# A change to a kernel

A Trainium2 kernel in raw Bass. Each change is traced through the code before it is run; then its result is given, and at the end why.

## The inputs

From the reference program:

~~~python
kernel_name = 'mk_gnn_preln_d4_gnn_r32_db1a64'
~~~

The reference program's inputs, by name, type and shape:

~~~text
x: float32 [3125, 256]
src: int32 [53125]
dst: int32 [53125]
edge_attr_3: float32 [53125, 3]
edge_type_3: int32 [53125]
edge_weight: float32 [53125]
node_type_4: int32 [3125]
L0_gnn_W: float32 [256, 256]
L0_gnn_b: float32 [256]
L0_gnn_W1: float32 [256, 256]
L0_gnn_b1: float32 [256]
L0_gnn_W2: float32 [256, 256]
L0_gnn_b2: float32 [256]
L1_gnn_W: float32 [256, 256]
L1_gnn_b: float32 [256]
L2_gnn_W_Q: float32 [3, 4, 8, 32, 32]
L2_gnn_W_K: float32 [3, 4, 8, 32, 32]
L2_gnn_W_V: float32 [3, 4, 8, 32, 32]
L2_gnn_W_E: float32 [3, 3, 8, 32, 32]
L2_gnn_mu: float32 [3, 8, 3]
L2_gnn_Wo: float32 [3, 256, 256]
L2_gnn_bo: float32 [3, 256]
L2_gnn_ln1_g: float32 [3, 256]
L2_gnn_ln1_b: float32 [3, 256]
L2_gnn_ln2_g: float32 [3, 256]
L2_gnn_ln2_b: float32 [3, 256]
L2_gnn_w1: float32 [3, 256, 1024]
L2_gnn_b1: float32 [3, 1024]
L2_gnn_w2: float32 [3, 1024, 256]
L2_gnn_b2: float32 [3, 256]
L2_gnn_out_g: float32 [256]
L2_gnn_out_b: float32 [256]
L3_gnn_W: float32 [256, 256]
L3_gnn_a_src: float32 [8, 32]
L3_gnn_a_dst: float32 [8, 32]
L3_gnn_edge_W: float32 [256, 3]
L3_gnn_edge_b: float32 [256]
L3_gnn_bias: float32 [256]
~~~

## The kernel

This version passes the check below. Parts that the changes do not touch are left out, as marked.

~~~python
import concourse.bass as bass
from concourse import mybir
from contextlib import ExitStack
F32 = mybir.dt.float32
I32 = mybir.dt.int32
U8 = mybir.dt.uint8
ALU = mybir.AluOpType
ACT = mybir.ActivationFunctionType
AX = mybir.AxisListType
P = 128
N = 3125
NB = 25
NP = NB * P
D = 256
H = 8
HD = D // H
# ... lines 17 to 25 left out
KT = 4
# ... lines 27 to 29 left out
U = 5
WT = 16
WP, WQ, WG = WT // 2, WT // 4, NT // WT
# ... lines 33 to 36 left out
SRC, DST = 0, 1
assert NPR % (2 * GP) == 0 and NB % U == 0 and T % 22 == 0 and NT % WT == 0 and NT % 4 == 0 and CH <= P
def wait(eng, sem, value):
    if isinstance(value, int) and value <= 0:
        return
    eng.wait_ge(sem, value)
    if not isinstance(value, int):
        eng.nop(nofuse=True)
def at(tensor, index):
    if isinstance(index, int):
        return tensor[:, index, :]
    return tensor[:, bass.ds(index, 1), :].rearrange("p a b -> p (a b)")
def spread(ap, axis, count):
    shape = list(ap.shape)
    shape.insert(axis, count)
    return ap.unsqueeze(axis).broadcast_to(shape)
def load_blocks(nc, engine, c, first, count):
    _, blocks = nc.values_load_multi_w_load_instructions(
        c.block_i[0:1, bass.ds(first + GP, count)], engines=[engine], min_val=0, max_val=NB - 1,
        skip_runtime_bounds_check_because="the table of blocks holds none above NB - 1")
    return blocks
class Stage:
# ... lines 59 to 70 left out
    def sb(self, name, shape, dt=F32):
        return self.stack.enter_context(self.nc.sbuf_tensor(f"{self.name}_{name}", shape, dt))
    def ps(self, name, shape, dt=F32):
        return self.stack.enter_context(self.nc.psum_tensor(f"{self.name}_{name}", shape, dt))
    def sem(self, name):
        self.sems.append(self.stack.enter_context(self.nc.semaphore(f"{self.name}_{name}")))
        return self.sems[-1]
# ... lines 78 to 81 left out
        filled, counted, made = st.sem("filled"), st.sem("counted"), st.sem("made")
        count_i, turns_i = st.sb("count_i", [P, P], I32), st.sb("turns_i", [P, NPR], I32)
        part_i, eighth_i = st.sb("part_i", [P, 1], I32), st.sb("eighth_i", [P, 1], I32)
        part, eighth, within = (st.sb(x, [P, 1]) for x in ("part", "eighth", "within"))
        split = st.sem("split")
        block = st.block()
        @block.gpsimd
        def _(pool):
            pool.memset(c.ident[:, :], 0.0).then_inc(filled, 1)
            pool.memset(c.ones[:, :], 1.0).then_inc(filled, 1)
            pool.memset(c.blank[:, :], 0.0)
            pool.iota(count_i[:, :], pattern=[[1, P]], base=0, channel_multiplier=0)
            pool.iota(turns_i[:, :], pattern=[[1, NPR]], base=0, channel_multiplier=0)
            pool.iota(part_i[:, :], pattern=[[1, 1]], base=0, channel_multiplier=1).then_inc(counted, 1)
            pool.wait_ge(filled, 2)
            pool.affine_select(out=c.ident[:, :], in_=c.ident[:, :], compare_op=ALU.not_equal, fill=1.0, base=0,
                               pattern=[[-1, P]], channel_multiplier=1)
# ... lines 99 to 120 left out
        cleared, landed, packed, counted, summed, stored = (
            st.sem(x) for x in ("cleared", "landed", "packed", "counted", "summed", "stored"))
        block = st.block()
        whole = E // T
        cut = whole // 16 * 16
# ... lines 126 to 163 left out
        def _(pe):
            pe.wait_ge(counted, NB + 1)
            pe.matmul(total[:, :], c.ones[:, :], less[:, :], start=True, stop=True).then_inc(summed, 1)
def pair_tables(st, c):
    size, size_i, nothing = st.sb("size", [P, NB]), st.sb("size_i", [P, NB], I32), st.sb("nil", [P, NB])
    offset, step = st.sb("offset", [P, NB + 1]), st.sb("step", [P, NB + 1])
    reached, stepped = st.sb("reached", [P, NPR, NB + 1]), st.sb("stepped", [P, NPR, NB + 1])
    start = st.sb("start", [P, NPR])
    done, tables_ready = st.sem("done"), st.sem("tables_ready")
    def steps(dve):
        count = [0]
        def then(instruction):
            count[0] += 1
            instruction.then_inc(done, 1)
            dve.wait_ge(done, count[0])
# ... lines 179 to 203 left out
        _, starts = nc.values_load_multi_w_load_instructions(
            c.start_i[0:1, i:i + K], engines=[mybir.EngineType.SP], min_val=0, max_val=E,
            skip_runtime_bounds_check_because="the table of starts holds none above E")
# ... lines 207 to 217 left out
        sums, turned = st.ps("sums", [NB, P]), st.ps("turned", [P, NB])
        total = st.sb("total", [NB, P])
        split, marked, hot, used, tallied, flipped = (
            st.sem(x) for x in ("split", "marked", "hot", "used", "tallied", "flipped"))
        landed, blanked = st.sem("landed"), st.sem("blanked")
        tabulate, tables_ready = pair_tables(st, c)
        block = st.block()
        @block.sync
        def _(sp):
            for k in range(KT):
                sp.dma_start(c.sum_rows[k].rearrange("(p t) f -> p (t f)", p=P), c.blank[:, :]).then_inc(blanked, 16)
            sp.wait_ge(tables_ready, 1)
            fetch_pairs(nc, sp, c, landed)
            sp.wait_ge(landed, 16 * NPR)
            sp.wait_ge(blanked, 16 * KT)
# ... lines 233 to 259 left out
        def _(pe):
            for g in range(T // C):
                wait(pe, hot, g + 1)
                for k in range(C):
                    t = g * C + k
                    last = pe.matmul(sums[:, :], highs[g % 2][:, k, :], lows[g % 2][:, k, :], start=t == 0,
                                     stop=t == T - 1)
                last.then_inc(used, 1)
            pe.wait_ge(tallied, 1)
            pe.transpose(turned[:, :], total[:, :], c.ident[0:NB, 0:NB]).then_inc(flipped, 1)
# ... lines 270 to 272 left out
        safe, rooted = st.sem("safe"), st.sem("rooted")
        full, seen = st.sb("full", [P, NB]), st.sb("seen", [P, NB])
        block = st.block()
        @block.vector
        def _(dve):
            dve.tensor_scalar(full[:, :], degree, 1.0, None, ALU.add).then_inc(safe, 1)
            dve.wait_ge(safe, 1)
            dve.memset(degree, 0.0)
            dve.tensor_scalar(seen[:, :], full[:, :], 0.0, None, ALU.is_gt)
            dve.tensor_scalar(full[:, :], full[:, :], 1e-30, None, ALU.max).then_inc(safe, 1)
            dve.wait_ge(safe, 2)
            dve.reciprocal(full[:, :], full[:, :]).then_inc(safe, 1)
            dve.wait_ge(rooted, 1)
            dve.tensor_tensor(c.dinv[:, o, :], c.dinv[:, o, :], seen[:, :], ALU.mult)
        @block.scalar
        def _(act):
            act.wait_ge(safe, 3)
            act.activation(c.dinv[:, o, :], full[:, :], ACT.Sqrt).then_inc(rooted, 1)
def load_pairs(nc, c):
    with Stage(nc, "meta") as st:
        done = st.sem("done")
# ... lines 294 to 305 left out
        flipped, keyed, placed, split, clipped_ready, filled, stored = (
            st.sem(x) for x in ("flipped", "keyed", "placed", "split", "clipped_ready", "filled", "stored"))
        block = st.block()
# ... lines 309 to 324 left out
            def then(instruction):
                count[0] += 1
                instruction.then_inc(done, 1)
                dve.wait_ge(done, count[0])
# ... lines 329 to 386 left out
        def _(act):
            for f in range(4):
                last = act.activation(fields[:, f, :, :], c.raw[:, :, :, 4 + f], ACT.Copy)
            last.then_inc(split, 1)
def normalize(nc, c, name, source, target, relu=False, gain=None, bias=None, add_to=None):
    with Stage(nc, name) as st:
        stats = st.sb("stats", [P, NB, 6])
        mean, var, gap = st.sb("mean", [P, NB]), st.sb("var", [P, NB]), st.sb("gap", [P, NB])
        scaled = [st.sb(f"scaled{s}", [P, D]) for s in range(U)]
        done, safe, rooted, counted = st.sem("done"), st.sem("safe"), st.sem("rooted"), st.sem("counted")
        centered, gained, biased, ended = (st.sem(x) for x in ("centered", "gained", "biased", "ended"))
        block = st.block()
# ... lines 399 to 401 left out
            def then(instruction):
                count[0] += 1
                instruction.then_inc(done, 1)
                dve.wait_ge(done, count[0])
# ... lines 406 to 447 left out
        def _(act):
            act.wait_ge(safe, 1)
            act.activation(gap[:, :], var[:, :], ACT.Sqrt).then_inc(rooted, 1)
# ... lines 451 to 468 left out
def linear(nc, c, name, source, weights, columns, finish, after=None):
    with Stage(nc, name) as st:
        here, here_ready = [st.sb(f"here{s}", [P, D]) for s in range(2)], st.sem("here_ready")
        turned = [st.sb(f"turned{s}", [P, 2, P]) for s in range(2)]
        flips = [st.ps(f"flips{s}", [P, 2, P]) for s in range(2)]
        product = [st.ps(f"product{s}", [P, columns]) for s in range(2)]
        flipped, turned_ready, product_ready, product_free = (
            st.sem(x) for x in ("flipped", "turned_ready", "product_ready", "product_free"))
        stored = st.sem("stored")
        block = st.block()
# ... lines 479 to 481 left out
            def flip(t, s):
                wait(pe, here_ready, t + 1)
                for k in range(2):
                    last = pe.transpose(flips[s][:, k, :], here[s][:, k * P:(k + 1) * P], c.ident[:, :])
                last.then_inc(flipped, 1)
# ... lines 487 to 515 left out
        def _(dve):
            def end(t, s):
                wait(dve, product_ready, t + 1)
                finish(dve, t, s, product[s]).then_inc(product_free, 1)
            each_block(dve, end)
        if after is not None:
            @block.sync
            def _(sp):
                sp.wait_ge(product_free, NB + 2)
                after(sp, stored)
def two_layers(nc, c, name, source, w1, b1, chunks, func, w2, finish):
    with Stage(nc, name) as st:
        here, here_ready = [st.sb(f"here{s}", [P, D]) for s in range(2)], st.sem("here_ready")
        turned = [st.sb(f"turned{s}", [P, 2, P]) for s in range(2)]
        hidden = [st.sb(f"hidden{s}", [P, chunks, P]) for s in range(2)]
        flips = st.ps("flips", [P, 2, P])
        before = [st.ps(f"before{s}", [P, chunks, P]) for s in range(2)]
        product = [st.ps(f"product{s}", [P, D]) for s in range(2)]
        flipped, turned_ready, before_ready, hidden_ready, product_ready, product_free = (
            st.sem(x) for x in ("flipped", "turned_ready", "before_ready", "hidden_ready", "product_ready",
                                "product_free"))
        block = st.block()
# ... lines 538 to 540 left out
            def flip(t, s):
                wait(pe, here_ready, t + 1)
                wait(pe, turned_ready, t + 1)
                for k in range(2):
                    last = pe.transpose(flips[:, k, :], here[s][:, k * P:(k + 1) * P], c.ident[:, :])
                last.then_inc(flipped, 1)
# ... lines 547 to 553 left out
            def down(t, s):
                wait(pe, hidden_ready, t + 1)
                wait(pe, product_free, t + 1)
                for j in range(chunks):
                    last = pe.matmul(product[s][:, :], hidden[s][:, j, :], w2[:, j, :], start=j == 0,
                                     stop=j == chunks - 1)
                last.then_inc(product_ready, 1)
# ... lines 561 to 573 left out
        def _(act):
# ... lines 575 to 577 left out
            def through(t, s):
                wait(act, before_ready, t + 1)
                for j in range(chunks):
                    last = act.activation(hidden[s][:, j, :], before[s][:, j, :], func, bias=b1[:, j:j + 1])
                last.then_inc(hidden_ready, 1)
# ... lines 583 to 590 left out
        def _(dve):
            def end(t, s):
                wait(dve, product_ready, t + 1)
                finish(dve, t, s, product[s]).then_inc(product_free, 1)
            each_block(dve, end)
def spread_sum(nc, c, name):
    ring, hots = 4, 3
    with Stage(nc, name) as st:
# ... lines 599 to 610 left out
        cleared, lowered, identical, spare, hot_ready, same_ready, repeated, moved, row_ready, counted = (
            st.sem(x) for x in ("cleared", "lowered", "identical", "spare", "hot_ready", "same_ready", "repeated",
                                "moved", "row_ready", "counted"))
        mixed_ready, taken, turned, packed, message_ready, delivered = (
# ... lines 615 to 618 left out
        block = st.block()
# ... lines 620 to 638 left out
        def _(sp):
            def load_wide(g):
                if g < WG:
                    wait(sp, repeated, (g - 1) * WQ)
                    wait(sp, same_ready, (g - 1) * WQ)
                    own = c.source_rows[g * WT:(g + 1) * WT, :].rearrange("(a t) e -> a (t e)", a=1)
# ... lines 645 to 648 left out
            for n in range(quads):
                own = slice(n * 4 * P, (n + 1) * 4 * P)
# ... lines 651 to 656 left out
            for s in range(2):
                for stored in (hot_stored, turn_stored):
                    sp.wait_ge(stored[s], 16 * (quads // 2))
        @block.vector
        def _(dve):
            def mark(n):
                wait(dve, mixed_ready, n - hots + 1)
                wait(dve, packed, n - hots + 1)
                dve.tensor_tensor(hot[n % hots][:, :, :], spread(c.count[:, :], 1, 4),
                                  spread(c.local[:, 4 * n:4 * n + 4], 2, P), ALU.is_equal).then_inc(hot_ready, 1)
# ... lines 667 to 679 left out
            def move(n):
                own = slice(4 * n, 4 * n + 4)
# ... lines 682 to 684 left out
            def place(n):
                own = slice(4 * n, 4 * n + 4)
                dve.wait_ge(moved, n + 1)
                dve.tensor_tensor(row_of[:, own], repeats[:, own], c.source[:, own], ALU.add).then_inc(row_ready, 1)
            def tally(j, b):
                dve.wait_ge(turned, j + 1)
                wait(dve, counted, j)
                to = c.degree[:, bass.ds(b, 1)]
                dve.tensor_tensor(to, to, number[:, j:j + 1], ALU.add).then_inc(counted, 1)
# ... lines 694 to 712 left out
        def _(act):
            def deliver(n):
                for i in range(2):
# ... lines 716 to 718 left out
                    act.activation(rows[n % ring][:, 2 * i:2 * i + 2, :], message[n % 2][:, 2 * i:2 * i + 2, :], ACT.Copy
                                   ).then_inc(delivered, 1)
            for n in range(quads):
                act.wait_ge(mixed_ready, n + 1)
                wait(act, message_ready, 2 * (n - 1))
                act.activation(share[n % 2][:, :, :], mixed[n % 2][:, :, 0, :], ACT.Copy).then_inc(taken, 1)
                if n >= 2:
                    act.wait_ge(turn_stored[n % 2], 16 * (n // 2))
                for i in range(2):
                    j = 2 * n + i
                    act.activation(turn8[n % 2][:, 2 * i * P:2 * (i + 1) * P].rearrange("p (u e) -> p u e", u=2),
                                   mixed[n % 2][:, 2 * i:2 * i + 2, 1, :], ACT.Copy, accum_out=number[:, j:j + 1]
                                   ).then_inc(turned, 1)
# ... lines 732 to 736 left out
                act.activation(hot8[n % 2][:, :], hot[n % hots][:, :, :].rearrange("p u n -> p (u n)"), ACT.Copy
# ... lines 738 to 740 left out
        def _(pe):
            def mix(n):
# ... lines 743 to 745 left out
                wait(pe, turned, 2 * (n - 1))
# ... lines 747 to 750 left out
            def send(n, b):
                pe.wait_ge(taken, n + 1)
                for i in range(2):
                    wait(pe, delivered, 2 * (n - 2) + i + 1)
                    for k in range(2):
                        u = 2 * i + k
                        last = pe.matmul(message[n % 2][:, u, :], share[n % 2][:, u, :], at(c.q, b[i])[:, 0:D],
                                         start=True, stop=True)
                    last.then_inc(message_ready, 1)
            pe.wait_ge(identical, 1)
            mix(0)
            for n in range(quads):
                if n % 4 == 0:
                    blocks = load_blocks(nc, mybir.EngineType.PE, c, 2 * n, 8)
# ... lines 765 to 786 stand in the diff
            def then(instruction):
# ... lines 788 to 803 stand in the diff
        rows = [st.sb(f"rows{s}", [P, 4, D]) for s in range(ring)]
        hot = [st.sb(f"hot{s}", [P, 4, P]) for s in range(hots_held)]
        sums = [st.ps(f"sums{s}", [P, 512]) for s in range(held)]
        fields = [st.sb(f"fields{s}", [4, WT, P]) for s in range(2)]
        code = [st.sb(f"code{s}", [P, 4, D]) for s in range(2)]
        code_ps = [st.ps(f"code_ps{s}", [P, 2, D]) for s in range(2)]
        landed = [st.sem(f"landed{s}") for s in range(ring)]
        hot_ready, sums_ready, added, cleared, coded, code_ready = (
            st.sem(x) for x in ("hot_ready", "sums_ready", "added", "cleared", "coded", "code_ready"))
        code_stored, fields_landed = ([st.sem(f"{x}{s}") for s in range(2)] for x in ("code_stored", "fields"))
        block = st.block()
        @block.gpsimd
        def _(pool):
            for n in range(NT // 4):
                wait(pool, sums_ready, 2 * (n - ring + 1))
                for u in range(4):
                    t = 4 * n + u
                    pool.indirect_dma_start(rows[n % ring][:, u, :], None, table,
                                            bass.IndirectOffsetOnAxis(ap=c.index[:, t:t + 1], axis=0)
# ... lines 823 to 826 left out
        def _(dve):
            def mark(n):
                wait(dve, sums_ready, 2 * (n - hots_held + 1))
                dve.tensor_tensor(hot[n % hots_held][:, :, :], spread(c.count[:, :], 1, 4),
                                  spread(c.local[:, 4 * n:4 * n + 4], 2, P), ALU.is_equal).then_inc(hot_ready, 1)
            def add(j, b):
# ... lines 833 to 837 left out
                to = at(target, b)[:, 0:D]
                dve.tensor_tensor(to, to, sums[j % held][:, 0:D], ALU.add).then_inc(added, 1)
            def shift(j):
# ... lines 841 to 843 left out
                dve.scalar_tensor_tensor(code[j // 2 % 2][:, j % 2 * 2:j % 2 * 2 + 2, :], code_ps[j % 2][:, :, :],
                                         0.0, spread(offset, 1, 2), ALU.max, ALU.add).then_inc(code_ready, 1)
# ... lines 846 to 900 left out
def fetch(nc, name, copies):
    with Stage(nc, name) as st:
        landed = st.sem("landed")
        block = st.block()
        @block.sync
        def _(sp):
            for to, source in copies:
                sp.dma_start(to, source).then_inc(landed, 16)
            sp.wait_ge(landed, 16 * len(copies))
def attend(nc, c, name, table, width, values, typed, spare=()):
    index_of = c.typed_index if typed else c.index[:, :]
    held, codes = 3, 4
    with Stage(nc, name) as st:
# ... lines 914 to 919 left out
        turned = [st.sb(f"turned{k}", [P, 4, P]) for k in range(2)]
# ... lines 921 to 928 left out
        gap, fall, diag = st.sb("gap", [H, 1]), st.sb("fall", [H, 1]), st.sb("diag", [H, H])
# ... lines 930 to 937 left out
        if not typed:
            code = [st.sb(f"code{k}", [P, 4, D]) for k in range(codes)]
            code_landed = [st.sem(f"code_landed{k}") for k in range(codes)]
            summed, joined = st.sem("summed"), st.sem("joined")
        landed = [st.sem(f"landed{s}") for s in range(ring)]
# ... lines 943 to 952 left out
        block = st.block()
# ... lines 954 to 967 left out
        def _(sp):
# ... lines 969 to 976 left out
            def load_pens(n):
                wait(sp, zz_ready, n - 1)
                wait(sp, shrink_ready, n - 2)
                own = c.mask_rows[n * WT:(n + 1) * WT, 0:4 * P]
# ... lines 981 to 998 left out
        def _(dve):
            def product(n, q):
# ... lines 1001 to 1106 left out
            for n in range(WG + 1):
                m = n - 1
                more, chain, tail = n < WG, m >= 0, m >= 1
                if chain:
                    blocks = load_blocks(nc, mybir.EngineType.DVE, c, max(m - 1, 0) * WP, 2 * WP if tail else WP)
                    before, now = blocks[0:WP], blocks[-WP:]
# ... lines 1113 to 1178 left out
        def _(act):
# ... lines 1180 to 1193 left out
            def drop(m):
                if m >= 1:
                    wait(act, gap_ready, m)
                    act.activation(fall[:, :], gap[:, :], ACT.Exp, scale=c.linked[:, m:m + 1]).then_inc(fall_ready, 1)
# ... lines 1198 to 1218 left out
        def _(pe):
            def ask(n, q, b):
                quad = n * WQ + q
                wait(pe, turned_ready, quad + 1)
# ... lines 1223 to 1251 left out
            def unflatten(m):
# ... lines 1253 to 1257 left out
                pe.transpose(below_ps, zz[:, :], c.ident[:, :]).then_inc(below_ready, 1)
# ... lines 1259 to 1289 left out
                total(m, 4)
                total(m, 5)
            for j in range(6, WP):
                total(WG - 1, j)
class Buffers:
    pass
def matrix(w):
    return w.rearrange("(k p) n -> p k n", p=P)
def row(v, n):
# ... lines 1299 to 1309 stand in the diff
            return dve.tensor_scalar(at(c.q, t)[:, 0:D], product[:, :], c.dinv[:, SRC, bass.ds(t, 1)] if not
# ... lines 1311 to 1328 stand in the diff
        block = st.block()
        @block.vector
        def _(dve):
            count = [0]
            def then(instruction):
                count[0] += 1
                instruction.then_inc(done, 1)
                dve.wait_ge(done, count[0])
            then(dve.tensor_tensor(c.h[:, :, :], c.acc[:, :, 0:D], c.q[:, :, 0:D], ALU.add))
            then(dve.tensor_tensor(c.h[:, :, :], c.h[:, :, :], spread(c.dinv[:, DST, :], 2, D), ALU.mult))
            then(dve.tensor_tensor(c.h[:, :, :], c.h[:, :, :], spread(bias[:, :], 1, NB), ALU.add))
            then(dve.tensor_scalar(c.h[:, :, :], c.h[:, :, :], 0.0, None, ALU.max))
# ... lines 1341 to 1357 stand in the diff
    types, kinds = a["L2_gnn_W_Q"].shape[1], a["L2_gnn_W_E"].shape[1]
    table = c.kv_rows.rearrange("(y n) w -> n y w", y=kinds)
    parts = 2 + kinds
    with Stage(nc, f"qkv{layer}") as st:
        weights = st.sb("weights", [P, H, parts, HD])
        with Stage(nc, f"fold{layer}") as sf:
            wk, wk_t = sf.sb("wk", [P, H, HD]), sf.sb("wk_t", [HD, H, P])
            we, scale = sf.sb("we", [HD, H, kinds, HD]), sf.sb("scale", [HD, H, kinds])
            flips, folded = sf.ps("flips", [HD, H, P]), sf.ps("folded", [P, 2, 512])
            landed, scaled, flipped, turned, folded_ready = (
                sf.sem(x) for x in ("landed", "scaled", "flipped", "turned", "folded_ready"))
# ... lines 1369 to 1371 left out
            def _(sp):
                for t in range(types):
                    r = slice(t * HD, (t + 1) * HD)
                    for to, name in ((weights[r, :, 0, :], "W_Q"), (weights[r, :, 1, :], "W_V"), (wk[r, :, :], "W_K")):
                        sp.dma_start(to, a[f"L2_gnn_{name}"][layer, t, :, :, :].rearrange("h d e -> d h e")
# ... lines 1377 to 1380 left out
                sp.dma_start(scale[:, :, :].rearrange("p h y -> p (h y)"),
# ... lines 1382 to 1385 left out
            def _(pe):
                pe.wait_ge(landed, 16 * copies)
                for h in range(H):
                    last = pe.transpose(flips[:, h, :], wk[:, h, :], c.ident[:, :])
                last.then_inc(flipped, 1)
                pe.wait_ge(turned, 1)
# ... lines 1392 to 1397 left out
            def _(dve):
                dve.wait_ge(landed, 16 * copies)
                dve.tensor_scalar(scale[:, :, :], scale[:, :, :], float(HD) ** -0.5, None, ALU.mult).then_inc(scaled, 1)
                dve.wait_ge(scaled, 1)
                dve.tensor_tensor(we[:, :, :, :], we[:, :, :, :], spread(scale[:, :, :], 3, HD), ALU.mult
                                  ).then_inc(scaled, 1)
                dve.wait_ge(flipped, 1)
                for k in range(2):
                    last = dve.tensor_copy(wk_t[:, 4 * k:4 * k + 4, :], flips[:, 4 * k:4 * k + 4, :])
                last.then_inc(turned, 1)
# ... lines 1408 to 1412 left out
        turned = [st.sb(f"turned{s}", [P, H, P]) for s in range(2)]
        key_rows = [st.sb(f"key_rows{s}", [P, kinds, D]) for s in range(2)]
        value_rows = [st.sb(f"value_rows{s}", [P, D]) for s in range(2)]
        flips = st.ps("flips", [P, H, P])
        product = [st.ps(f"product{s}", [P, 3, 512]) for s in range(2)]
        here_ready, flipped, turned_ready, product_ready, rows_ready, values_ready, kept = (
            st.sem(x) for x in ("here_ready", "flipped", "turned_ready", "product_ready", "rows_ready",
                                "values_ready", "kept"))
        stored = [st.sem(f"stored{s}") for s in range(2)]
        puts = 1 + kinds
        block = st.block()
# ... lines 1424 to 1442 left out
        def _(dve):
            def part(t, s):
                wait(dve, flipped, t - 1)
# ... lines 1446 to 1450 left out
            def end(t, s, i):
                wait(dve, product_ready, t + 1)
                wait(dve, stored[s], i * (16 * puts))
                for to, source in (pieces(s, 0, at(c.q, t)[:, 0:D].rearrange("p (h e) -> p h e", h=H)) +
                                   pieces(s, 1, value_rows[s][:, :].rearrange("p (h e) -> p h e", h=H))):
                    last = dve.tensor_copy(to, source)
                last.then_inc(values_ready, 1)
# ... lines 1458 to 1463 left out
        def _(act):
# ... lines 1465 to 1470 left out
            def end(t, s, i):
                wait(act, values_ready, t + 1)
                wait(act, stored[s], i * (16 * puts))
                for y in range(kinds):
                    for to, source in pieces(s, 2 + y, key_rows[s][:, y, :].rearrange("p (h e) -> p h e", h=H)):
                        last = act.activation(to, source, ACT.Copy)
                last.then_inc(rows_ready, 1)
            lagged(act, turn, end)
        @block.tensor
        def _(pe):
            def flip(t, s):
                wait(pe, here_ready, t + 1)
                wait(pe, turned_ready, t)
                for h in range(H):
                    last = pe.transpose(flips[:, h, :], here[s][:, h, :, :].rearrange("p y d -> p (y d)"),
                                        c.ident[:, :])
                last.then_inc(flipped, 1)
# ... lines 1488 to 1511 left out
def divide(nc, c, name, floor, finish):
    with Stage(nc, name) as st:
        total = st.sb("total", [P, NB * H])
        done = st.sem("done")
        block = st.block()
# ... lines 1517 to 1519 left out
            def then(instruction):
                count[0] += 1
                instruction.then_inc(done, 1)
                dve.wait_ge(done, count[0])
# ... lines 1524 to 1529 left out
def dense(nc, c, a, l, mask, follow):
    CN = NB // U
    kinds, types = a["L2_gnn_W_E"].shape[1], a["L2_gnn_W_Q"].shape[1]
    parts = 2 + kinds
    OUT, MLP, KEYS = range(3)
    steps = [(OUT, t) for t in range(2 * U)]
# ... lines 1536 to 1544 left out
    drawn = {}
    for i, (kind, t) in enumerate(steps):
# ... lines 1547 to 1552 left out
    with Stage(nc, f"L2d{l}") as st:
        wo, w1, w2 = st.sb("wo", [P, 2, D]), st.sb("w1", [P, 2, 4 * D]), st.sb("w2", [P, 8, D])
        b1, rows = st.sb("b1", [P, 8]), st.sb("rows", [P, 6, D])
        total = st.sb("total", [P, NB * H])
        turned = [st.sb(f"turned{s}", [P, 4, P]) for s in range(3)]
        hidden = [st.sb(f"hidden{s}", [P, 8, P]) for s in range(2)]
        stats = st.sb("stats", [P, 2 * U, 6])
        mean, var, gap = (st.sb(x, [P, 2 * U]) for x in ("mean", "var", "gap"))
        scaled, part = st.sb("scaled", [P, U, D]), st.sb("part", [P, 2, D])
        flips = [st.ps(f"flips{s}", [P, 4, P]) for s in range(2)]
        before = [st.ps(f"before{s}", [P, 4, P]) for s in range(2)]
        product = [st.ps(f"product{s}", [P, 512]) for s in range(2)]
        draft = [st.ps(f"draft{s}", [P, 512]) for s in range(2)]
        done, divided, moved, flipped, turned_ready, product_ready, product_free, before_ready, hidden_ready = (
            st.sem(x) for x in ("done", "divided", "moved", "flipped", "turned_ready", "product_ready",
                                "product_free", "before_ready", "hidden_ready"))
        mid, safe, rooted, centered, gained, first_ready, second_ready = (
            st.sem(x) for x in ("mid", "safe", "rooted", "centered", "gained", "first_ready", "second_ready"))
# ... lines 1571 to 1588 left out
        block = st.block()
        chunk_of_nodes = c.kept_rows.rearrange("(b p) d -> p b d", p=P)
        def own(g):
            return slice(g * U, (g + 1) * U)
# ... lines 1593 to 1636 left out
            def then(instruction):
                count[0] += 1
                instruction.then_inc(done, 1)
                dve.wait_ge(done, count[0])
# ... lines 1641 to 1807 left out
            def root(g):
                lo, hi = (0 if g + 1 < CN else U), (2 * U if g >= 1 else U)
                act.wait_ge(safe, g + 2)
                act.activation(gap[:, lo:hi], var[:, lo:hi], ACT.Sqrt).then_inc(rooted, 1)
# ... lines 1812 to 1876 left out
            def down(t):
                p = drawn[(MLP, t)]
                pe.wait_ge(hidden_ready, 2 * t + 2)
                wait(pe, product_free, p - 1)
                for j in range(8):
                    last = pe.matmul(product[p % 2][:, 0:D], hidden[t % 2][:, j, :], w2[:, j, :], start=j == 0,
                                     stop=j == 7)
                last.then_inc(product_ready, 1)
# ... lines 1885 to 1911 left out
        kind_i, kind = st.sb("kind_i", [P, NB], I32), st.sb("kind", [P, NB])
        cleared, landed, made = st.sem("cleared"), st.sem("landed"), st.sem("made")
        block = st.block()
        full = N // P * P
        @block.sync
        def _(sp):
            sp.wait_ge(cleared, 1)
            sp.dma_start(kind_i[:, 0:NB - 1], a["node_type_4"]).then_inc(landed, 16)
            sp.dma_start(kind_i[0:N - full, NB - 1:NB], a["node_type_4_rest"]).then_inc(landed, 16)
        @block.vector
        def _(dve):
            dve.memset(kind_i[:, :], 0).then_inc(cleared, 1)
            dve.wait_ge(landed, 32)
            dve.tensor_copy(kind[:, :], kind_i[:, :]).then_inc(made, 1)
            dve.wait_ge(made, 1)
            for y in range(mask.shape[1]):
                dve.tensor_scalar(mask[:, y, :], kind[:, :], float(y), None, ALU.is_equal)
# ... lines 1929 to 1931 left out
        block = st.block()
        @block.sync
        def _(sp):
            chip, dram = c.x[:, :, :], c.parked.rearrange("(b p) d -> p b d", p=P)
            sp.dma_start(*((chip, dram) if back else (dram, chip))).then_inc(moved, 16)
            sp.wait_ge(moved, 16)
# ... lines 1938 to 1958 left out
        part, mid = st.sb("part", [P, 2, D]), st.sem("mid")
# ... lines 1960 to 1963 left out
        def end(dve, t, s, product):
            dve.tensor_copy(at(c.h, t), product[:, :])
            dve.tensor_tensor(part[:, s, :], product[:, :], ends[:, :], ALU.mult).then_inc(mid, 1)
            wait(dve, mid, t + 1)
            return dve.tensor_reduce(at(top, t), part[:, s, :].rearrange("p (h d) -> p h d", h=H), AX.X, ALU.add)
# ... lines 1969 to 1977 left out
        bias = st.sb("bias", [P, D])
# ... lines 1979 to 1984 left out
def program(nc, a, out):
    c = Buffers()
    with ExitStack() as ctx:
        def sb(name, shape, dt=F32):
            return ctx.enter_context(nc.sbuf_tensor(name, shape, dt))
        c.ident, c.count = sb("ident", [P, P]), sb("count", [P, P])
        c.x = sb("x", [P, NB, D])
        c.dinv = sb("dinv", [P, 2, NB])
        c.degree, c.spare_row = sb("degree", [P, NB]), sb("spare_row", [P, 1])
# ... lines 1994 to 2000 left out
        c.source_rows = nc.dram_tensor("source_rows", [NT, P], F32, kind="Internal").ap()
        c.sum_rows = [nc.dram_tensor(f"sum_rows{k}", [NP + P, D], F32, kind="Internal").ap() for k in range(KT)]
        c.kv_rows = nc.dram_tensor("kv_rows", [3 * NP, 2 * D], F32, kind="Internal").ap()
        c.feature_rows = nc.dram_tensor("feature_rows", [NP, D + H], F32, kind="Internal").ap()
        c.parked = nc.dram_tensor("parked", [NP, D], F32, kind="Internal").ap()
        c.rows256 = nc.dram_tensor("rows256", [NP, D], F32, kind="Internal").ap()
        c.kept_rows = nc.dram_tensor("kept_rows", [NP, D], F32, kind="Internal").ap()
        c.mask_rows = nc.dram_tensor("mask_rows", [NT, 5 * P], F32, kind="Internal").ap()
# ... lines 2009 to 2012 left out
        with ExitStack() as prep:
            def psb(name, shape, dt=F32):
                return prep.enter_context(nc.sbuf_tensor(name, shape, dt))
            c.ones, c.blank = psb("ones", [P, P]), psb("blank", [P, (NP + P) // P * D])
            c.block, c.raw = psb("block", [P, NPR]), psb("raw", [CH, 2, PAIR, EF])
# ... lines 2018 to 2024 left out
        c.hold, c.acc = sb("hold", [P, NB * D]), sb("acc", [P, NB, VC])[:, :, :]
# ... lines 2026 to 2035 left out
        cleared, landed = st.sem("cleared"), st.sem("landed")
        block = st.block()
        @block.vector
        def _(dve):
            dve.memset(c.x[:, NB - 1, :], 0.0).then_inc(cleared, 1)
        @block.sync
        def _(sp):
            full = N // P * P
            sp.dma_start(c.x[:, 0:NB - 1, :], x[0:full, :].rearrange("(b p) d -> p b d", p=P)).then_inc(landed, 16)
            sp.wait_ge(cleared, 1)
            sp.dma_start(c.x[0:N - full, NB - 1, :], x[full:N, :]).then_inc(landed, 16)
            sp.wait_ge(landed, 32)
def store_nodes(nc, c, out):
    with Stage(nc, "store") as st:
        stored = st.sem("stored")
        block = st.block()
        @block.sync
        def _(sp):
            full = N // P * P
            sp.dma_start(out[0:full, :].rearrange("(b p) d -> p b d", p=P), c.x[:, 0:NB - 1, :]).then_inc(stored, 16)
            sp.dma_start(out[full:N, :], c.x[0:N - full, NB - 1, :]).then_inc(stored, 16)
            sp.wait_ge(stored, 32)
# ... lines 2058 to 2082 left out
~~~

## The check

Each version is built for the chip and then run in the instruction-level simulator with its race detector on. The run must end, and the outputs must be finite and agree with the reference within bounds. A version can fail by a data race, a semaphore race, a deadlock, NaN or inf, wrong values, a read of memory that it has not written, or a refusal by the build. The simulator fills memory that was never written with NaN and refuses most reads of bytes that still belong to an earlier tile. The race detector takes semaphore waits and drains, with what follows from them, as order. Queue order serves between TensorE's matmuls and transposes, except in the row-tile case below; on another engine it does not order a compute instruction's write after an earlier compute instruction's read, whatever the distance. It also counts as data races, when nothing orders them, two engines on one PSUM bank and 32-partition quadrant, reads included; two matmuls from different row tiles of one tiling mode into one bank and quadrant; and two Pool instructions in which different Q7 cores both read or both write the same 16 partitions, the cores being counted from each operand's start partition. A wait on an engine's compute instruction covers its earlier compute instructions. Most reads of SBUF or PSUM bytes last written under another tensor's name are refused, padding included.

## Change 1, to the kernel above

~~~diff
--- before.py
+++ after.py
@@ -765,22 +765,62 @@
                 if n + 1 < quads:
                     mix(n + 1)
                 send(n, blocks[2 * n % 8:2 * n % 8 + 2])
-def total_tables(nc, c, name, bias):
+def between_sums(nc, c, name, bias, w1, b1, w2, b2, w):
+    CN = NB // U
+    UP, NEXT = range(2)
+    steps = [(UP, t) for t in range(2 * U)]
+    for t in range(NB):
+        steps.append((NEXT, t))
+        if t + 2 * U < NB:
+            steps.append((UP, t + 2 * U))
+    drawn = {}
+    for i, step in enumerate(steps):
+        if step[0] == NEXT:
+            drawn[step] = len(drawn)
+        if i and steps[i - 1][0] == UP:
+            drawn[steps[i - 1]] = len(drawn)
     with Stage(nc, name) as st:
         others = [st.sb(f"other{k}", [P, NB, D])[:, :, :] for k in range(2)]
         parts = [c.h, c.acc[:, :, 0:D]] + others
-        landed = [st.sem(f"landed{g}") for g in range(NB // U)]
-        done = st.sem("done")
+        turned = [st.sb(f"turned{s}", [P, 2, P]) for s in range(3)]
+        hidden = [st.sb(f"hidden{s}", [P, 2, P]) for s in range(2)]
+        full, seen = st.sb("full", [P, NB]), st.sb("seen", [P, NB])
+        stats = st.sb("stats", [P, U, 6])
+        mean, var, gap, shift = (st.sb(x, [P, U]) for x in ("mean", "var", "gap", "shift"))
+        part = st.sb("part", [P, 2, D])
+        flips = [st.ps(f"flips{s}", [P, 512]) for s in range(2)]
+        before = [st.ps(f"before{s}", [P, 512]) for s in range(2)]
+        product = [st.ps(f"product{s}", [P, 512]) for s in range(2)]
+        landed = [st.sem(f"landed{g}") for g in range(CN)]
+        done, paired, summed, flipped, turned_ready, before_ready, hidden_ready, product_ready, product_free = (
+            st.sem(x) for x in ("done", "paired", "summed", "flipped", "turned_ready", "before_ready", "hidden_ready",
+                                "product_ready", "product_free"))
+        mid, safe, rooted, shifted, normed, counted, count_rooted, stored = (
+            st.sem(x) for x in ("mid", "safe", "rooted", "shifted", "normed", "counted", "count_rooted", "stored"))
         block = st.block()
+        table = c.rows256.rearrange("(b p) d -> p b d", p=P)
+        def own(g):
+            return slice(g * U, (g + 1) * U)
         @block.sync
         def _(sp):
-            for g in range(NB // U):
+            for g in range(CN):
                 for k in range(KT):
-                    sp.dma_start(parts[k][:, g * U:(g + 1) * U, :],
+                    sp.dma_start(parts[k][:, own(g), :],
                                  c.sum_rows[k][g * U * P:(g + 1) * U * P, :].rearrange("(b p) d -> p b d", p=P)
                                  ).then_inc(landed[g], 16)
-            for g in range(NB // U):
-                sp.wait_ge(landed[g], 16 * KT)
+            for g in range(CN):
+                sp.wait_ge(product_free, drawn[(NEXT, own(g).stop - 1)] + 1)
+                sp.dma_start(table[:, own(g), :], c.q[:, own(g), 0:D]).then_inc(stored, 16)
+            sp.wait_ge(stored, 16 * CN)
+        @block.gpsimd
+        def _(pool):
+            for g in range(CN):
+                pool.wait_ge(landed[g], 16 * KT)
+                pool.tensor_tensor(others[0][:, own(g), :], others[0][:, own(g), :], others[1][:, own(g), :], ALU.add
+                                   ).then_inc(paired, 1)
+                pool.wait_ge(paired, 2 * g + 1)
+                pool.tensor_tensor(others[0][:, own(g), :], others[0][:, own(g), :], c.q[:, own(g), 0:D], ALU.add
+                                   ).then_inc(paired, 1)
         @block.vector
         def _(dve):
             count = [0]
@@ -788,16 +828,151 @@
                 count[0] += 1
                 instruction.then_inc(done, 1)
                 dve.wait_ge(done, count[0])
-            for g in range(NB // U):
-                own = slice(g * U, (g + 1) * U)
-                to, one, two, three = (x[:, own, :] for x in parts)
+            def count_edges():
+                then(dve.tensor_scalar(full[:, :], c.degree[:, :], 1.0, None, ALU.add))
+                dve.tensor_scalar(seen[:, :], full[:, :], 0.0, None, ALU.is_gt)
+                then(dve.tensor_scalar(full[:, :], full[:, :], 1e-30, None, ALU.max))
+                dve.reciprocal(full[:, :], full[:, :]).then_inc(counted, 1)
+            def add_tables(g):
                 dve.wait_ge(landed[g], 16 * KT)
-                dve.tensor_tensor(two, two, three, ALU.add)
-                then(dve.tensor_tensor(to, to, one, ALU.add))
-                then(dve.tensor_tensor(two, two, c.q[:, own, 0:D], ALU.add))
-                then(dve.tensor_tensor(to, to, two, ALU.add))
-                then(dve.tensor_tensor(to, to, spread(c.dinv[:, SRC, own], 2, D), ALU.mult))
-                then(dve.tensor_tensor(to, to, spread(bias[:, :], 1, U), ALU.add))
+                then(dve.tensor_tensor(c.h[:, own(g), :], c.h[:, own(g), :], c.acc[:, own(g), 0:D], ALU.add))
+                dve.wait_ge(paired, 2 * g + 2)
+                then(dve.tensor_tensor(c.h[:, own(g), :], c.h[:, own(g), :], others[0][:, own(g), :], ALU.add))
+                for t in range(g * U, (g + 1) * U):
+                    dve.scalar_tensor_tensor(c.h[:, t, :], c.h[:, t, :], c.dinv[:, SRC, t:t + 1], bias, ALU.mult, ALU.add
+                                             ).then_inc(summed, 1)
+            def add_up(t):
+                i = drawn[(UP, t)]
+                dve.wait_ge(product_ready, i + 1)
+                dve.tensor_tensor(part[:, t % 2, :], product[i % 2][:, 0:D], b2, ALU.add).then_inc(mid, 1)
+                dve.wait_ge(mid, t + 1)
+                dve.tensor_tensor(c.x[:, t, :], c.x[:, t, :], part[:, t % 2, :], ALU.add).then_inc(product_free, 1)
+            def measure(g):
+                dve.wait_ge(product_free, drawn[(UP, own(g).stop - 1)] + 1)
+                for k in range(U):
+                    last = dve.bn_stats(stats[:, k, :], c.x[:, g * U + k, :])
+                then(last)
+                wait(dve, normed, g * U)
+                then(dve.tensor_tensor(mean[:, :], stats[:, :, 1], stats[:, :, 4], ALU.add))
+                then(dve.tensor_tensor(gap[:, :], stats[:, :, 1], stats[:, :, 4], ALU.subtract))
+                then(dve.tensor_scalar(mean[:, :], mean[:, :], -0.5, None, ALU.mult))
+                then(dve.tensor_tensor(gap[:, :], gap[:, :], gap[:, :], ALU.mult))
+                then(dve.tensor_tensor(var[:, :], stats[:, :, 2], stats[:, :, 5], ALU.add))
+                then(dve.tensor_scalar(var[:, :], var[:, :], 1.0 / D, 1e-5, ALU.mult, ALU.add))
+                then(dve.scalar_tensor_tensor(var[:, :], gap[:, :], 0.25, var[:, :], ALU.mult, ALU.add))
+                dve.reciprocal(var[:, :], var[:, :]).then_inc(safe, 1)
+            def shift_mean(g):
+                dve.wait_ge(rooted, g + 1)
+                dve.tensor_tensor(shift[:, :], mean[:, :], gap[:, :], ALU.mult).then_inc(shifted, 1)
+            def scale_next(t):
+                i = drawn[(NEXT, t)]
+                dve.wait_ge(product_ready, i + 1)
+                dve.tensor_scalar(c.q[:, t, 0:D], product[i % 2][:, 0:D], c.dinv[:, DST, t:t + 1], None, ALU.mult
+                                  ).then_inc(product_free, 1)
+            count_edges()
+            add_tables(0)
+            add_tables(1)
+            for t in range(U):
+                add_up(t)
+            measure(0)
+            for t in range(U, 2 * U):
+                if t == U + 1:
+                    shift_mean(0)
+                if t == U + 2:
+                    add_tables(2)
+                add_up(t)
+            dve.wait_ge(count_rooted, 1)
+            then(dve.tensor_tensor(c.dinv[:, DST, :], c.dinv[:, DST, :], seen[:, :], ALU.mult))
+            for t in range(NB):
+                g, s = t // U, t % U
+                if s == 0 and g + 1 < CN:
+                    measure(g + 1)
+                if s == 2 and g + 1 < CN:
+                    shift_mean(g + 1)
+                if s == 3 and g + 3 < CN:
+                    add_tables(g + 3)
+                scale_next(t)
+                if t + 2 * U < NB:
+                    add_up(t + 2 * U)
+        @block.scalar
+        def _(act):
+            def drain(i):
+                act.wait_ge(flipped, i + 1)
+                if i >= 3:
+                    kind, t = steps[i - 3]
+                    if kind == UP:
+                        act.wait_ge(before_ready, t + 1)
+                    if kind == NEXT:
+                        act.wait_ge(product_ready, drawn[(NEXT, t)] + 1)
+                act.activation(turned[i % 3][:, :, :], flips[i % 2][:, 0:2 * P].rearrange("p (k e) -> p k e", k=2), ACT.Copy
+                               ).then_inc(turned_ready, 1)
+            def through(t):
+                act.wait_ge(before_ready, t + 1)
+                if t >= 2:
+                    act.wait_ge(product_ready, drawn[(UP, t - 2)] + 1)
+                for j in range(2):
+                    last = act.activation(hidden[t % 2][:, j, :], before[t % 2][:, j * P:(j + 1) * P], ACT.Relu,
+                                          bias=b1[:, j:j + 1])
+                last.then_inc(hidden_ready, 1)
+            def root(g):
+                act.wait_ge(safe, g + 1)
+                act.activation(gap[:, :], var[:, :], ACT.Sqrt).then_inc(rooted, 1)
+                act.wait_ge(shifted, g + 1)
+                for k in range(U):
+                    act.activation(c.h[:, g * U + k, :], c.x[:, g * U + k, :], ACT.Relu, bias=shift[:, k:k + 1],
+                                   scale=gap[:, k:k + 1]).then_inc(normed, 1)
+            act.wait_ge(counted, 1)
+            act.activation(c.dinv[:, DST, :], full[:, :], ACT.Sqrt).then_inc(count_rooted, 1)
+            drain(0)
+            for i, (kind, t) in enumerate(steps):
+                if i + 1 < len(steps):
+                    drain(i + 1)
+                if kind == UP:
+                    through(t)
+                    if t == U + 1:
+                        root(0)
+                if kind == NEXT and t % U == 1 and t // U + 1 < CN:
+                    root(t // U + 1)
+        @block.tensor
+        def _(pe):
+            def flip(i):
+                kind, t = steps[i]
+                wait(pe, turned_ready, i - 1)
+                pe.wait_ge(summed if kind == UP else normed, t + 1)
+                for k in range(2):
+                    last = pe.transpose(flips[i % 2][:, k * P:(k + 1) * P], c.h[:, t, k * P:(k + 1) * P], c.ident[:, :])
+                last.then_inc(flipped, 1)
+            def work(i):
+                kind, t = steps[i]
+                pe.wait_ge(turned_ready, i + 1)
+                if kind == UP:
+                    wait(pe, hidden_ready, t - 1)
+                    for j in range(2):
+                        for k in range(2):
+                            last = pe.matmul(before[t % 2][:, j * P:(j + 1) * P], w1[:, k, j * P:(j + 1) * P],
+                                             turned[i % 3][:, k, :], start=k == 0, stop=k == 1)
+                    last.then_inc(before_ready, 1)
+                if kind == NEXT:
+                    p = drawn[(NEXT, t)]
+                    wait(pe, product_free, p - 1)
+                    for k in range(2):
+                        last = pe.matmul(product[p % 2][:, 0:D], turned[i % 3][:, k, :], w[:, k, :], start=k == 0,
+                                         stop=k == 1)
+                    last.then_inc(product_ready, 1)
+            def down(t):
+                p = drawn[(UP, t)]
+                pe.wait_ge(hidden_ready, t + 1)
+                wait(pe, product_free, p - 1)
+                for j in range(2):
+                    last = pe.matmul(product[p % 2][:, 0:D], hidden[t % 2][:, j, :], w2[:, j, :], start=j == 0, stop=j == 1)
+                last.then_inc(product_ready, 1)
+            flip(0)
+            for i, (kind, t) in enumerate(steps):
+                if i + 1 < len(steps):
+                    flip(i + 1)
+                work(i)
+                if i and steps[i - 1][0] == UP:
+                    down(steps[i - 1][1])
 def gather_sum(nc, c, name, table, target, encode, offset):
     ring, hots_held, held = 8, 3, 3
     with Stage(nc, name) as st:
@@ -1299,11 +1474,12 @@
     return v.rearrange("(a n) -> a n", a=1)[:, :].broadcast_to([P, n])
 def layer0(nc, c, a):
     with Stage(nc, "L0") as st:
-        w, w1, w2 = (st.sb(x, [P, 2, D]) for x in ("w", "w1", "w2"))
+        w, w1, w2, next_w = (st.sb(x, [P, 2, D]) for x in ("w", "w1", "w2", "next_w"))
         b, b2 = st.sb("b", [P, D]), st.sb("b2", [P, D])
         b1 = st.sb("b1", [P, 2])
         fetch(nc, "L0w", [(w[:, :, :], matrix(a["L0_gnn_W"])), (w1[:, :, :], matrix(a["L0_gnn_W1"])),
-                          (w2[:, :, :], matrix(a["L0_gnn_W2"])), (b[:, :], row(a["L0_gnn_b"], D)),
+                          (w2[:, :, :], matrix(a["L0_gnn_W2"])), (next_w[:, :, :], matrix(a["L1_gnn_W"])),
+                          (b[:, :], row(a["L0_gnn_b"], D)),
                           (b2[:, :], row(a["L0_gnn_b2"], D)), (b1[:, :], a["L0_gnn_b1"])])
         normalize(nc, c, "L0n", c.x, c.h, relu=True)
         def scale(dve, t, s, product):
@@ -1311,18 +1487,7 @@
                                      isinstance(t, int) else c.dinv[:, SRC, t:t + 1], None, ALU.mult)
         linear(nc, c, "L0p", c.h, w, D, scale)
         spread_sum(nc, c, "L0s")
-        total_tables(nc, c, "L0d", b)
-        inverse_root(nc, c, "L0r", c.degree[:, :], DST)
-        with Stage(nc, "L0o") as so:
-            part, mid = so.sb("part", [P, 2, D]), so.sem("mid")
-            def end(dve, t, s, product):
-                dve.tensor_tensor(part[:, s, :], product[:, :], b2[:, :], ALU.add).then_inc(mid, 1)
-                wait(dve, mid, t + 1)
-                return dve.tensor_tensor(at(c.x, t), at(c.x, t), part[:, s, :], ALU.add)
-            two_layers(nc, c, "L0m", c.h, w1, b1, 2, ACT.Relu, w2, end)
-def store_table(sp, stored, c):
-    sp.dma_start(c.rows256.rearrange("(b p) d -> p b d", p=P), c.q[:, :, 0:D]).then_inc(stored, 16)
-    sp.wait_ge(stored, 16)
+        between_sums(nc, c, "L0m", b[:, :], w1, b1, w2, b2[:, :], next_w)
 def degree_scale(nc, c, name, bias):
     with Stage(nc, name) as st:
         done = st.sem("done")
@@ -1341,17 +1506,12 @@
             then(dve.tensor_tensor(c.x[:, :, :], c.x[:, :, :], c.h[:, :, :], ALU.add))
 def layer1(nc, c, a):
     with Stage(nc, "L1") as st:
-        w, b = st.sb("w", [P, 2, D]), st.sb("b", [P, D])
+        b = st.sb("b", [P, D])
         encode, offset = st.sb("encode", [4, D]), st.sb("offset", [P, D])
-        fetch(nc, "L1w", [(w[:, :, :], matrix(a["L1_gnn_W"])), (b[:, :], row(a["L1_gnn_b"], D)),
+        fetch(nc, "L1w", [(b[:, :], row(a["L1_gnn_b"], D)),
                           (encode[0:3, :], a["L3_gnn_edge_W"]),
                           (encode[3:4, :], a["L3_gnn_edge_b"].rearrange("(a n) -> a n", a=1)),
                           (offset[:, :], row(a["L3_gnn_a_dst"].rearrange("h d -> (h d)"), D))])
-        normalize(nc, c, "L1n", c.x, c.h, relu=True)
-        def scale(dve, t, s, product):
-            return dve.tensor_scalar(at(c.q, t)[:, 0:D], product[:, :], c.dinv[:, DST, bass.ds(t, 1)] if not
-                                     isinstance(t, int) else c.dinv[:, DST, t:t + 1], None, ALU.mult)
-        linear(nc, c, "L1p", c.h, w, D, scale, after=lambda sp, stored: store_table(sp, stored, c))
         gather_sum(nc, c, "L1s", c.rows256, c.acc, encode[:, :], offset[:, :])
         degree_scale(nc, c, "L1d", b)
 def queries_keys_values(nc, c, a, layer, mask):
~~~

### Trace

1. The diff, hunk by hunk.
 - `total_tables` becomes `between_sums`. It adds a schedule `steps`/`drawn`; SBUF tiles `turned` x3, `hidden` x2, `full`, `seen`, `stats`, `mean`, `var`, `gap`, `shift`, `part`; and six PSUM tiles of [P, 512]. It also adds semaphores from `paired` to `stored`.
 - The sync block loads the four tables and stores `c.q` to `c.rows256` per group. A new Pool block adds tables into `others[0]`.
 - The Vector block gets `count_edges`, `add_tables`, `add_up`, `measure`, `shift_mean` and `scale_next`.
 - The Scalar block gets `drain`, `through` and `root`. The Tensor block gets `flip`, `work` and `down`.
 - `layer0` adds `next_w` and drops the inverse root and the two-layer stage; the function `store_table` goes too.
 - `layer1` drops `w`, `normalize` and `linear`.

2. Schedule numbers. NB = 25, U = 5, CN = 5. `steps` begins UP0..UP9 at i = 0..9, then NEXT0 (10), UP10 (11), NEXT1 (12), UP11 (13), up to NEXT14 (38), UP24 (39), NEXT15 (40), and NEXT24 (49). For i = 1..9 the second `if` sets `drawn[UP0..UP8]` = 0..8. At i = 10 the first `if` sets `drawn[NEXT0]` = 9 and the second sets `drawn[UP9]` = 10. At i = 12, NEXT1 = 11 and UP10 = 12. In the middle, NEXT5 = 19 and UP14 = 20. At the tail, NEXT14 = 37, UP23 = 38, NEXT15 = 39, UP24 = 40 and NEXT24 = 49. This equals the order in which `work(i)` and then `down` issue products, so the producer numbering is consistent.

3. Table sums. `add_tables(0)` waits `landed[0]` >= 64, which is four loads of 16. Pool waits for the same value, adds `others[1]`, waits `paired` >= 1, then adds `c.q` and reaches 2. Vector waits `paired` >= 2 before reading `others[0]`. Pool touches SBUF only, with equal partition ranges and a semaphore wait between its dependent instructions. `summed` rises 5 per group, so `flip(0)` asking for 1 is met. After `add_tables(2)` it is 15, enough for UP10, which asks for 11. These places close.

4. First UP trips. `flip(0)` writes bank `flips[0]`, `drain(0)` copies it to `turned[0]`, and `work(0)` waits `turned_ready` >= 1 and fills `before[0]`. Does the second `start=True`, for j = 1, damage j = 0? The Trainium skill's PSUM page says `first_mm` clears bits and leaves data. The j = 0 group is already complete, so its result stands. `through(0)` fills `hidden[0]`, and `down(0)` at i = 1 writes `product[0]` and raises `product_ready` to 1. `add_up(0)` waits for 1, and ends by raising `product_free` to 1.

5. Can Vector reach the end of its first ten UPs? `measure(0)` asks for `drawn[(UP, 4)] + 1` = 5 on `product_free`; `add_up(0..4)` have supplied 5. It raises `safe` to 1. Vector then runs `add_up(5)`, whose product comes from `down(5)` at i = 6, and enters `shift_mean(0)`, waiting `rooted` >= 1. Scalar enters `root(0)` after `through(6)`, which needs `before_ready` >= 7 and product UP4. PE supplies both without anything from `shift_mean`: `work(6)` needs `hidden_ready` >= 5 and `down(5)` needs `product_free` >= 4. Thus `rooted` = 1, then `shifted` = 1, then `normed` rises to 5.

6. The rest of that stretch. `add_up(6)` through `add_up(9)` follow. Product 10 (UP9) needs `product_free` >= 9, supplied by `add_up(0..8)`. Product 9 (NEXT0) needs 8 and `normed` >= 1. So `add_up(9)` with `product_ready` >= 11 is met, and `product_free` becomes 10. `count_rooted` >= 1 needs only `counted`, raised at the start by `count_edges`. Vector reaches its final loop with `product_free` = 10.

7. At t = 0, s = 0, the loop calls `measure(1)` before `scale_next(0)`. Its first line is `dve.wait_ge(product_free, drawn[(UP, own(g).stop - 1)] + 1)`. `own(1).stop - 1` = 9 and `drawn[(UP, 9)]` = 10 by step 2, so the threshold is 11. Who can raise `product_free`? The printed increments are the last lines of `add_up` and `scale_next`, both on Vector. Ten have been issued, and the eleventh would be `scale_next(0)`, behind this wait. Does PE or Scalar add one? `work` and `down` raise `product_ready`, `drain` raises `turned_ready`, `through` raises `hidden_ready`; sync and PE only wait on `product_free`. Nothing supplies 11, so Vector waits on itself for ever.

8. Recount against an off-by-one: UP0..UP8 take 0..8, NEXT0 takes 9 because it is drawn before its predecessor, and UP9 takes 10. Draw index equals consumption index here for UP0..UP8, while no NEXT lies between. Vector consumes UP9 before NEXT0, so after `add_up(9)` the count is 10 while the wait presumes 11. `measure(0)` escaped because only UPs precede it.

9. The same order mismatch elsewhere: product 11 (NEXT1) reuses bank 1, held by product 9, and PE waits for `product_free` >= 10. That is met by `add_up(9)`, not by `scale_next(0)`, which reads bank 1. PE may therefore write over NEXT0's product before it is read. Yet `scale_next(0)` never issues because of step 7, so the second access of that pair does not occur in this run.

10. Remaining places. `root(0)` writes `c.h` blocks 0..4 after `before_ready` >= 7, past PE's transposes of them. `scale_next` would write `c.q` only after `add_tables` waited on Pool's read of that group. PSUM use is six one-bank tiles of eight. `next_w` is fetched before use inside `layer0`'s stage. The added SBUF tiles are about 11 KiB per partition, and the total cannot be formed from the printed lines. Operands are legal: `scalar_tensor_tensor` takes [P, 1] from SBUF, and `add_up` has a single PSUM input.

11. Weighing. The self-wait in `measure(1)` is certain on every schedule and comes before the overwritten product could be read. The sync block's first store also waits for `drawn[(NEXT, 4)] + 1` = 18, never reached. The forecast is a hang, with the bank 1 overwrite a secondary possibility.

Verdict before the run: it deadlocks (chance of passing: 3 in 100).

### Result

The version deadlocked.

~~~text
DeadlockException: Deadlock detected!
simulate(): machine quiescent with 24 timeline(s) still parked — deadlock:
  core 0 I-15528: parked on SemWait { wait: SyncWait { sync_type: semaphore, id: 186, ant_name: Some("L0m_product_free"), wait_mode: sem_ge_imm, wait_value: Some(18), wait_reg: None }, receive_overhead_ns: 0 }
  core 0 I-15669: parked on SemWait { wait: SyncWait { sync_type: semaphore, id: 186, ant_name: Some("L0m_product_free"), wait_mode: sem_ge_imm, wait_value: Some(11), wait_reg: None }, receive_overhead_ns: 7 }
  core 0 I-15994: parked on SemWait { wait: SyncWait { sync_type: semaphore, id: 188, ant_name: Some("L0m_safe"), wait_mode: sem_ge_imm, wait_value: Some(2), wait_reg: None }, receive_overhead_ns: 8 }
[cut]
~~~

## Trying a fix

Steps 7 and 8 found it: the wait for 11 on `L0m_product_free` is `measure(1)`, `L0m_safe` at 2 is `root(1)` behind it, and 18 is the first store. Vector must consume in `drawn` order, UP9 after NEXT0, which also closes step 9. The message is cut.

~~~diff
--- before.py
+++ after.py
@@ -876,5 +876,5 @@
                 add_up(t)
             measure(0)
-            for t in range(U, 2 * U):
+            for t in range(U, 2 * U - 1):
                 if t == U + 1:
                     shift_mean(0)
@@ -886,5 +886,5 @@
             for t in range(NB):
                 g, s = t // U, t % U
-                if s == 0 and g + 1 < CN:
+                if s == 1 and g + 1 < CN:
                     measure(g + 1)
                 if s == 2 and g + 1 < CN:
@@ -893,6 +893,6 @@
                     add_tables(g + 3)
                 scale_next(t)
-                if t + 2 * U < NB:
-                    add_up(t + 2 * U)
+                if t + 2 * U - 1 < NB:
+                    add_up(t + 2 * U - 1)
         @block.scalar
         def _(act):
~~~

Vector now takes UP0 to UP8, NEXT0, UP9, NEXT1, UP10, which is `drawn` order. `measure(1)` at t = 1 finds 11, and `measure(4)` at t = 16 finds 41. `root(1)` follows `through(10)`, and `shift_mean(1)` needs nothing later than UP10, so no circle forms. NEXT1 waits for 10, which now counts `scale_next(0)`. The SBUF total and a hidden race remain risks, but a pass is likely. Chance of passing: 88 in 100.

The patched version passed the check.

The run confirms that the three hunks together end in a pass; none was run alone, and the patched version was not run on a chip. The patch cures the fault: Vector now consumes in `drawn` order, so the count that releases a bank covers its last reader. No wait is added and none is dropped. Vector gives up its lead: UP9 moves behind NEXT0, and `measure(1)` behind both. The try says that `shift_mean(1)` needs nothing later than UP10. It also needs UP11's transposes, because `drain(13)` stands ahead of `root(1)`; `add_tables(2)` has already supplied the `summed` they wait for, so no circle comes of it.

## Why change 1 failed

The deciding rule comes from the code: a wait for n on one semaphore stands for the release of the first n draws only if the first n increments come from their consumers. Before the change, `linear` and `two_layers` each gave one kind of product its own `product_free`; `each_block`, which sets the order of its consumers, is left out.

The code settles that a chip would hang on change 1 as well: no engine can supply the eleventh increment.

The trace in hindsight. The trace's forecast was right. Step 7 decided it, with step 8 giving the order mismatch; the message confirms steps 7 and 11. Step 10 is false where it says "about 11 KiB per partition". The printed new tiles come to 7,568 bytes in `between_sums` and 2,048 for `next_w`, 9,616 bytes or about 9.4 KiB.

The overwritten bank of step 9 follows from the code, but no run shows it.

The trace missed a later cycle in the failing version, which by the code would stop it even past `measure(1)`: `shift_mean(1)` stands behind `add_up(11)`, which needs `through(11)`; Scalar runs that after `root(1)`, which waits for `shift_mean(1)`. The patched version has no `add_up` later than `add_up(10)` ahead of `shift_mean(1)`, and `through(10)` precedes `root(1)`.

To carry over. Where one semaphore counts the releases of buffers drawn by two kinds of work, list the consumer's order beside the draw order across the seam from prologue to steady loop, and check two things. A wait on the engine that raises the semaphore needs its threshold supplied by instructions ahead of it, unless another engine also raises it. A wait on another engine needs the increments it counts to be the releases it means, and none of them to depend on that wait.
